# A change to a kernel

A Trainium2 kernel in raw Bass. Each change is traced through the code before it is run; then its result is given, and at the end why.

## The inputs

The reference program's inputs, by name, type and shape:

~~~text
x: float32 [3125, 32]
src: int32 [53125]
dst: int32 [53125]
edge_attr_10: float32 [53125, 10]
edge_attr_16: float32 [53125, 16]
edge_attr_3: float32 [53125, 3]
edge_weight: float32 [53125]
edge_weight1: float32 [53125, 1]
L0_gnn_W1m: float32 [80, 64]
L0_gnn_b1m: float32 [64]
L0_gnn_W2m: float32 [64, 32]
L0_gnn_b2m: float32 [32]
L0_gnn_W1u: float32 [64, 64]
L0_gnn_b1u: float32 [64]
L0_gnn_W2u: float32 [64, 32]
L0_gnn_b2u: float32 [32]
L1_gnn_Wl: float32 [3, 32, 256]
L1_gnn_bl: float32 [3, 256]
L1_gnn_Wr: float32 [3, 32, 256]
L1_gnn_br: float32 [3, 256]
L1_gnn_att: float32 [3, 8, 32]
L1_gnn_conv_bias: float32 [3, 32]
L1_gnn_bn_gamma: float32 [3, 32]
L1_gnn_bn_beta: float32 [3, 32]
L2_gnn_W1: float32 [10, 16]
L2_gnn_W2: float32 [16, 896]
L3_gnn_W1: float32 [3, 32, 32]
L3_gnn_bias1: float32 [32]
L3_gnn_gamma1: float32 [32]
L3_gnn_beta1: float32 [32]
L3_gnn_W2: float32 [3, 32, 32]
L3_gnn_bias2: float32 [32]
L3_gnn_gamma2: float32 [32]
L3_gnn_beta2: float32 [32]
~~~

## The kernel

This version passes the check below. Parts that the changes do not touch are left out, as marked.

~~~python
import concourse.bass as bass
from concourse import mybir
from concourse.alu_op_type import AluOpType as ALU
from contextlib import ExitStack
import itertools
import numpy as np
F32, I32, BF16, U8, F16 = mybir.dt.float32, mybir.dt.int32, mybir.dt.bfloat16, mybir.dt.uint8, mybir.dt.float16
ACT = mybir.ActivationFunctionType
AX = mybir.AxisListType
N, D, E = 3125, 32, 53125
PN, BN = 125, 25
R, J, W = 16, 1, 128
Q, G = 4, 4
C = -(-E // (R * W))
RW = C * W
EP = R * RW
T = R * J
FW = G * W
H = 8
# ... lines 20 to 29 left out
def went(n, back=0):
    return n + 1 + CREDIT - back
def after(eng, sem, count):
    if count > 0:
        eng.wait_ge(sem, count)
class Mem:
    pass
class Step:
# ... lines 38 to 48 left out
    def sb(self, name, shape, dt=F32):
        return self.stack.enter_context(self.nc.sbuf_tensor(f"{self.name}_{name}", shape, dt))
    def ps(self, name, shape, dt=F32):
        return self.stack.enter_context(self.nc.psum_tensor(f"{self.name}_ps_{name}", shape, dt))
    def sems(self, *names):
        made = {n: self.nc.alloc_semaphore(f"{self.name}_{n}") for n in names}
        self.semaphores += made.values()
        return made
    def block(self):
        return self.stack.enter_context(self.nc.Block())
def allocate(nc, ctx, a):
    m = Mem()
    def sb(name, shape, dt):
        return ctx.enter_context(nc.sbuf_tensor(name, shape, dt))
    m.ident = sb("ident", [128, 128], F32)
# ... lines 64 to 67 left out
    m.last = sb("last_edge", [128, BN], I32)
    m.some = sb("some_edges", [PN, BN], F32)
    m.cross_t = sb("crosses", [R - 1, BN, PN], F32)
# ... lines 71 to 76 left out
    m.rows = m.rows_wide[:, :, 0:D]
    m.ones = sb("ones_over_n", [PN, PN], F32)
    m.table = nc.dram_tensor("node_table", [N, D], F32).ap()
# ... lines 80 to 97 left out
def graph_step(nc, m):
    a = m.a
    with Step(nc, "graph") as st:
        sb = st.sb
# ... lines 102 to 131 left out
        ps_t = st.ps("cross", [R - 1, 2, 4, 128], F32)
# ... lines 133 to 175 left out
            def step(ins):
                link(dve, s["chain"], n, ins)
# ... lines 178 to 264 left out
def links_step(nc, m):
    BLOCKS = [(b, min(128, C * T - b)) for b in range(0, C * T, 128)]
    with Step(nc, "links") as st:
        sb = st.sb
        s = st.sems("chain", "ordered", "turned", "copied", "stored")
# ... lines 270 to 272 left out
        ps_t = [st.ps(f"t{v}", [128, len(BLOCKS), W]) for v in range(3)]
# ... lines 274 to 277 left out
            def step(ins):
                link(dve, s["chain"], n, ins)
# ... lines 280 to 309 left out
        def _(sp):
            for v, to in enumerate((m.ew_n, m.grp_n, m.plc_n)):
                rows = to.rearrange("c q (g w) -> (c q g) w", w=W)
# ... lines 313 to 318 left out
        s = st.sems("chain", "var_ready", "std_ready")
# ... lines 320 to 326 left out
            def step(ins):
                link(dve, s["chain"], n, ins)
# ... lines 329 to 376 left out
def collect_step(nc, m, name, sums, rows, to=None):
    with Step(nc, name) as st:
        s = st.sems("chain", "border_loaded", "border_added", "rows_gathered")
        edge = st.sb("edge", [R - 1, D])
        ps_e = st.ps("edge", [PN, 2, 16, D])
# ... lines 382 to 404 left out
            link(dve, s["chain"], n, dve.tensor_tensor(a3, rows[0:PN, :, 0:D], m.some[:, :].unsqueeze(2).broadcast_to([PN, BN, D]), ALU.mult))
            dve.tensor_tensor(a3[:, 0:16, :], a3[:, 0:16, :], ps_e[:, 0, :, :], ALU.add)
            link(dve, s["chain"], n, dve.tensor_tensor(a3[:, 16:BN, :], a3[:, 16:BN, :], ps_e[:, 1, 0:BN - 16, :], ALU.add))
def scan_groups(dve, m, to, new, before, c):
    for g in range(G):
        last = dve.tensor_tensor_scan(to[:, g, :], m.keep[:, g, c * W:(c + 1) * W], new[:, g, :], before[:, g, W - 1:W],
                                      ALU.mult, ALU.add)
# ... lines 412 to 415 left out
def mp_edges_step(nc, m):
# ... lines 417 to 421 left out
    with Step(nc, "mp_edges") as st:
        sb, ps = st.sb, st.ps
# ... lines 424 to 428 left out
        rows = [sb(f"rows{k}", [128, R, D]) for k in range(DEEP)]
# ... lines 430 to 511 left out
        def _(act):
            act.wait_ge(s["w_loaded"], 16 * n_w)
            for t in range(C + 2):
# ... lines 515 to 525 left out
                if 0 <= t - 2 < C:
# ... lines 527 to 533 left out
                    act.activation(ob[c % 2][:, :], ps_s[:, :, :].rearrange("p g n -> p (g n)"), ACT.Copy).then_inc(s["sums_copied"], 1)
        @block.tensor
        def _(pe):
# ... lines 537 to 596 left out
            pe.wait_ge(s["w_loaded"], 16 * n_w)
# ... lines 598 to 611 left out
        def _(dve):
            n = [0]
            parts = [table[:, v, 0:BN * D] for v in range(3)]
# ... lines 615 to 632 left out
            dve.tensor_tensor(parts[2], rest[:, :], parts[1], ALU.subtract).then_inc(s["table_made"], 1)
# ... lines 634 to 656 left out
def mp_update_step(nc, m):
    a = m.a
    GB = 4
    with Step(nc, "mp_update") as st:
        sb = st.sb
        ps = st.ps
        s = st.sems("w_loaded", "joined", "transposed", "copied", "hidden_made", "hidden_ready", "out_made", "added", "bias_added")
        both = sb("both", [PN, BN, 2 * D])
# ... lines 665 to 670 left out
        ps_t = ps("ps_t", [64, 2, GB, 128])
# ... lines 672 to 676 left out
        def _(sp):
            sp.dma_start(w1[:, :], a.W1u).then_inc(s["w_loaded"], 16)
            sp.dma_start(w2[:, :], a.W2u).then_inc(s["w_loaded"], 16)
            sp.dma_start(b1[:, :], a.b1u.unsqueeze(1), allow_slow_non_contiguous=True).then_inc(s["w_loaded"], 16)
            sp.dma_start(b2[:, :], a.b2u.partition_broadcast(PN)).then_inc(s["w_loaded"], 16)
        @block.vector
        def _(dve):
            dve.tensor_copy(both[:, :, 0:D], m.h[:, :].rearrange("p (b f) -> p b f", f=D))
            dve.tensor_copy(both[:, :, D:2 * D], m.agg[:, :].rearrange("p (b f) -> p b f", f=D)).then_inc(s["joined"], 1)
            for g, bs in enumerate(groups):
                dve.wait_ge(s["transposed"], g + 1)
                dve.tensor_copy(bt[:, bs[0]:bs[-1] + 1, :], ps_t[:, g % 2, 0:len(bs), 0:PN]).then_inc(s["copied"], 1)
            dve.wait_ge(s["w_loaded"], 64)
            x3 = m.x[:, :].rearrange("p (b f) -> p b f", f=D)
            dve.tensor_tensor(x3, x3, b2[:, :].unsqueeze(1).broadcast_to([PN, BN, D]), ALU.add).then_inc(s["bias_added"], 1)
# ... lines 692 to 696 left out
        def _(act):
            act.wait_ge(s["w_loaded"], 64)
# ... lines 699 to 704 left out
        def _(pe):
            pe.wait_ge(s["joined"], 1)
            pe.wait_ge(s["w_loaded"], 64)
# ... lines 708 to 729 left out
def bn_dve(dve, s, n, b, y, out, gamma, beta):
    y3 = y[:, :].rearrange("p (b f) -> p b f", f=D)
    o3 = out[:, :].rearrange("p (b f) -> p b f", f=D)
    def over_nodes(turn, to):
        dve.sem_inc(s["stat_in"], 1)
        dve.wait_ge(s["stat_out"], turn)
        dve.tensor_reduce(b["part"][:, 0, :], b["ps"][:, 0, 0:BA * D].rearrange("p (b f) -> p f b", f=D), AX.X, ALU.add)
        link(dve, s["chain"], n, dve.tensor_reduce(
            b["part"][:, 1, :], b["ps"][:, 1, 0:(BN - BA) * D].rearrange("p (b f) -> p f b", f=D), AX.X, ALU.add))
        link(dve, s["chain"], n, dve.tensor_tensor(to[:, :], b["part"][:, 0, :], b["part"][:, 1, :], ALU.add))
    over_nodes(1, b["mean"])
    link(dve, s["chain"], n, dve.tensor_tensor(y3, y3, b["mean"][:, :].unsqueeze(1).broadcast_to([PN, BN, D]), ALU.subtract))
    link(dve, s["chain"], n, dve.tensor_tensor(b["sq"][:, :], y[:, :], y[:, :], ALU.mult))
    over_nodes(2, b["rstd"])
    dve.tensor_scalar(b["rstd"][:, :], b["rstd"][:, :], EPS, None, ALU.add).then_inc(s["bn_var"], 1)
    dve.wait_ge(s["bn_std"], 1)
    link(dve, s["chain"], n, dve.reciprocal(b["rstd"][:, :], b["rstd"][:, :]))
    link(dve, s["chain"], n, dve.tensor_tensor(b["rstd"][:, :], b["rstd"][:, :], gamma[:, :], ALU.mult))
    link(dve, s["chain"], n, dve.tensor_tensor(y3, y3, b["rstd"][:, :].unsqueeze(1).broadcast_to([PN, BN, D]), ALU.mult))
    link(dve, s["chain"], n, dve.tensor_tensor(o3, y3, beta[:, :].unsqueeze(1).broadcast_to([PN, BN, D]), ALU.add))
def bn_pe(pe, m, s, b, y):
    for turn, v in enumerate((y, b["sq"])):
        pe.wait_ge(s["stat_in"], turn + 1)
# ... lines 753 to 755 left out
def bn_act(act, s, b):
    act.wait_ge(s["bn_var"], 1)
    act.activation(b["rstd"][:, :], b["rstd"][:, :], ACT.Sqrt).then_inc(s["bn_std"], 1)
# ... lines 759 to 776 left out
    g.rows = m.rows_wide
# ... lines 778 to 794 left out
    t.ps = st.ps("lb", [128, 1])
    return t
WEIGHT_LOADS = (Q + 2 + 1 + 3, Q + 4)
def load_weights(sp, a, g, t, s, layer):
    for q in range(Q):
        sp.dma_start(g.wl[32 * q:32 * q + 32, :], a.Wl[layer]).then_inc(s["weights_loaded"], 16)
    sp.dma_start(t.att[:, :], a.att[layer].rearrange("h o -> (h o)").partition_broadcast(128)).then_inc(s["weights_loaded"], 16)
    for v, b in enumerate((a.bl[layer].rearrange("(h o) -> h o", h=H), a.br[layer].rearrange("(h o) -> h o", h=H), a.att[layer])):
        sp.dma_start(t.bh[:, v, :], b).then_inc(s["weights_loaded"], 16)
    for half in range(2):
        sp.dma_start(t.attc[:, half:half + 1], a.att[layer].rearrange("(t h) o -> t (h o)", t=2)[half].unsqueeze(1),
                     allow_slow_non_contiguous=True).then_inc(s["weights_loaded"], 16)
def load_other_weights(act, a, g, t, s, layer):
    for q in range(Q):
        act.dma_start(g.wr[32 * q:32 * q + 32, :], a.Wr[layer]).then_inc(s["others_loaded"], 16)
    for side, b in enumerate((a.bl, a.br)):
        for half in range(2):
            act.dma_start(t.bias[:, side, half:half + 1], b[layer, 128 * half:128 * half + 128].unsqueeze(1),
                          allow_slow_non_contiguous=True).then_inc(s["others_loaded"], 16)
def make_weights(dve, g, t, s, step):
# ... lines 815 to 817 left out
    dve.wait_ge(s["weights_loaded"], 16 * WEIGHT_LOADS[0])
    dve.wait_ge(s["others_loaded"], 16 * WEIGHT_LOADS[1])
    step(dve.tensor_tensor(t.bh[:, 0, :], t.bh[:, 0, :], t.bh[:, 1, :], ALU.add))
    step(dve.tensor_tensor(t.bh[:, 0, :], t.bh[:, 0, :], t.bh[:, 2, :], ALU.mult))
    dve.tensor_reduce(t.bh1[:, :], t.bh[:, 0, :], AX.X, ALU.add).then_inc(s["lb_ready"], 1)
    for w, to in ((g.wl, g.lin_s), (g.wr, g.lin_d)):
# ... lines 824 to 828 left out
    for half in range(2):
# ... lines 830 to 834 left out
    dve.wait_ge(s["lb_made"], 1)
    step(dve.tensor_scalar(g.lb[:, :], t.ps[:, :], 0.6, None, ALU.mult))
def gat_prepare_step(nc, m, g):
    with Step(nc, "gat_prepare") as st:
        s = st.sems("ids_loaded", "chain", "flags_ready", "flags_small", "head_ready", "head_t_made", "head_t_copied", "weights_loaded",
# ... lines 840 to 842 left out
        back, head, tail = st.sb("back", [128, RW], U8), st.sb("head", [128, RW], U8), st.sb("tail", [128, RW], U8)
        flags = st.sb("flags", [128, 2, R])
        ps_f = st.ps("flags", [H, 2, R])
# ... lines 846 to 859 left out
            def step(ins):
                link(dve, s["chain"], n, ins)
# ... lines 862 to 890 left out
        def _(pe):
            pe.wait_ge(s["head_ready"], 1)
            pe.transpose(ps_h[:, :], g.of_head[:, :], m.ident[:, :]).then_inc(s["head_t_made"], 1)
            pe.wait_ge(s["flags_ready"], 1)
            pe.matmul(ps_f[:, :, :], g.of_head[:, :], flags[:, :, :], start=True, stop=True).then_inc(s["flags_small"], 1)
            pe.wait_ge(s["head_t_copied"], 1)
            pe.wait_ge(s["lb_ready"], 1)
            pe.matmul(w.ps[:, :], g.of_head_t[:, :], w.bh1[:, :], start=True, stop=True).then_inc(s["lb_made"], 1)
def gat_scores_step(nc, m, g, layer):
# ... lines 900 to 904 left out
    with Step(nc, f"gat_scores{layer}") as st:
        sb, ps = st.sb, st.ps
        s = st.sems("chain", "state_zeroed", *[f"src_rows{k}" for k in range(DEEP)],
# ... lines 908 to 914 left out
        rows = [sb(f"rows{k}", [128, R, D]) for k in range(DEEP)]
# ... lines 916 to 942 left out
        def _(sp):
# ... lines 944 to 948 left out
            def load_groups(n):
                after(sp, s["mask_made"], (n - 1) * G1)
                sp.dma_start(grp[n % 2][:, :], m.grp_n[PERIOD * (n // Q), n % Q, :].partition_broadcast(PN))                  .then_inc(s[f"groups_loaded{n % 2}"], 16)
            def load_places(n):
                c, q, k = PERIOD * (n // Q), n % Q, n % 2
                after(sp, s["selected"], n - 1)
                sp.dma_start(plc[k][:, :], m.plc_n[c, q, :].partition_broadcast(128)).then_inc(s[f"places_loaded{k}"], 16)
# ... lines 956 to 1000 left out
        def _(act):
            def copy_sources(c):
# ... lines 1003 to 1005 left out
                act.activation(xs[c % DEEP][:, :, :], ps_xs[:, :, :], ACT.Copy).then_inc(s["src_copied"], 1)
# ... lines 1007 to 1013 left out
            def raise_(c):
                act.wait_ge(s["args_ready"], c + 1)
                after(act, s["summed"], c - 1)
                act.activation(exps[c % 2][:, :, :], args[c % 2][:, :, :], ACT.Exp).then_inc(s["exps_made"], 1)
# ... lines 1018 to 1051 left out
        def _(pe):
# ... lines 1053 to 1082 left out
            def project(c, half):
                if half == 0:
                    pe.wait_ge(s["src_copied"], c + 1)
                    pe.wait_ge(s["dst_scanned"], c + 1)
                for q in range(Q):
                    after(pe, s["u_bent"], (2 * c + half - 1) * Q + q + 1)
                    pe.matmul(ps_u[q][:, :, :], wl[32 * q:32 * q + 32, 128 * half:128 * half + 128],
                              xs[c % DEEP][32 * q:32 * q + 32, :, :], start=True, stop=False)
                for q in range(Q):
                    pe.matmul(ps_u[q][:, :, :], wr[32 * q:32 * q + 32, 128 * half:128 * half + 128],
                              xd[c % 2][32 * q:32 * q + 32, :, :], start=False, stop=True).then_inc(s["u_made"], 1)
            def logits(c):
                after(pe, s["logits_taken"], c)
                pe.transpose(ps_l[:, W:2 * W], begin[c % DEEP][:, :, :].rearrange("p r h -> p (r h)"), m.ident[:, :]).then_inc(s["own_turned"], 1)
# ... lines 1097 to 1106 left out
            def turn_nodes(v):
                to = (ps_xs, ps_xd)[v]
# ... lines 1109 to 1137 left out
            def own_back(v):
                size = 32 * (-(-len(blocks[v]) // Q))
                pe.wait_ge(s["own_biased"], v + 1)
                pe.transpose(ps_l[0:PN, W:W + size], high[0:size, 0:PN], m.ident[0:size, 0:size]).then_inc(s["own_back"], 1)
# ... lines 1142 to 1165 left out
        def _(dve):
            n = [0]
            def step(ins):
                link(dve, s["chain"], n, ins)
# ... lines 1170 to 1188 left out
            parts = [table[:, v, 0:BN * D] for v in range(3)]
# ... lines 1190 to 1193 left out
            dve.tensor_tensor(parts[2], rest[:, :], parts[1], ALU.subtract).then_inc(s["table_made"], 1)
# ... lines 1195 to 1197 left out
            for v in range(2):
# ... lines 1199 to 1204 left out
                dve.wait_ge(s["own_back"], v + 1)
# ... lines 1206 to 1253 left out
def gat_softmax_step(nc, m, g, layer):
    with Step(nc, f"gat_softmax{layer}") as st:
        sb, ps = st.sb, st.ps
        halves = ((0, RW // 2), (RW // 2, RW))
        s = st.sems("tiny_made", "logs_made", "chain", "ends_ready", "ends_small", "small_ready", "small_raised", "small_summed", "small_logs",
# ... lines 1259 to 1271 left out
        ps_e = ps("ends", [H, 2, R])
# ... lines 1273 to 1275 left out
        def _(pe):
            pe.wait_ge(s["ends_ready"], 1)
            pe.matmul(ps_e[:, :, :], g.of_head[:, :], ends[:, :, :], start=True, stop=True).then_inc(s["ends_small"], 1)
# ... lines 1279 to 1281 left out
        def _(act):
# ... lines 1283 to 1286 left out
            act.activation(arg[:, :, :, :], arg[:, :, :, :], ACT.Exp).then_inc(s["small_raised"], 1)
# ... lines 1288 to 1290 left out
            act.activation(three[:, :, :, :], three[:, :, :, :], ACT.Exp).then_inc(s["both_raised"], 1)
# ... lines 1292 to 1296 left out
            def step(ins):
                link(dve, s["chain"], n, ins)
# ... lines 1299 to 1347 left out
def gat_messages_step(nc, m, g, layer):
# ... lines 1349 to 1351 left out
    PW = 6 * W
    RING = 3
    with Step(nc, f"gat_messages{layer}") as st:
        sb, ps = st.sb, st.ps
        s = st.sems("state_zeroed", *[f"values_loaded{k}" for k in range(DEEP)], "shifted", "alpha_made",
# ... lines 1357 to 1360 left out
        parts = [sb(f"parts{k}", [128, 3, PW], BF16) for k in range(2)]
# ... lines 1362 to 1367 left out
        ps_y = [ps(f"y{q}", [128, FW]) for q in range(Q)]
        ps_a = [ps(f"a{k}", [128, FW]) for k in range(RING)]
        ps_m = ps("m", [128, G, W])
        NT = 2 * Q
# ... lines 1372 to 1390 left out
        def piece_of(c):
            return max(p for p, (first, _) in enumerate(PIECES) if first <= c)
# ... lines 1393 to 1397 left out
        def _(sp):
# ... lines 1399 to 1402 left out
            def move(p):
# ... lines 1404 to 1406 left out
                for part, made in enumerate(("first_made", "second_made", "third_made")):
                    sp.wait_ge(s[made], p + 1)
                    for j in range(G):
                        sp.dma_start(al[k][part * Q * H:(part + 1) * Q * H, j, 0:w], parts[k][32 * j:32 * j + 32, part, 0:w])\
# ... lines 1411 to 1430 left out
        def _(pe):
            def project(c, half):
                if half == 0:
                    pe.wait_ge(s[f"values_loaded{c % DEEP}"], 16 * (c // DEEP + 1))
                for q in range(Q):
                    after(pe, s["y_copied"], (2 * c + half - 1) * Q + q + 1)
                    pe.matmul(ps_y[q][:, :], wl[32 * q:32 * q + 32, 128 * half:128 * half + 128],
                              xs[c % DEEP][32 * q:32 * q + 32, :, :], start=True, stop=True).then_inc(s["y_made"], 1)
            def free_slot(c, x):
# ... lines 1440 to 1444 left out
                if x0 == NT:
                    pe.wait_ge(s["own_copied"], c0 + 1)
# ... lines 1447 to 1460 left out
            def own(c):
                free_slot(c, NT)
                pe.transpose(slot(c, NT)[:, 0:128], g.lse[:, c * W:(c + 1) * W], m.ident[:, :]).then_inc(s["own_turned"], 1)
# ... lines 1464 to 1471 left out
            def sums(c):
                pe.wait_ge(s["scanned"], c + 1)
                free_slot(c + 1, NT + 1 if c + 1 < C else 0)
                to = slot(c + 1, NT + 1 if c + 1 < C else 0)
                for j in range(G):
                    last = pe.transpose(to[:, j * 128:(j + 1) * 128], sc[c % 2][:, j, :], m.ident[:, :])
                last.then_inc(s["sums_turned"], 1)
            project(0, 0)
            for c in range(C):
                for t in range(NT):
# ... lines 1482 to 1484 left out
                    if t == 2:
                        project(c, 1)
                    if t == 5 and c + 1 < C:
                        project(c + 1, 0)
# ... lines 1489 to 1495 left out
        def _(dve):
            def shifted(p):
                w = columns(p)
                dve.tensor_tensor(weights(p), weights(p), g.lse[:, PIECES[p][0] * W:PIECES[p][0] * W + w], ALU.subtract).then_inc(s["shifted"], 1)
            def rest(p):
                k, w = p % 2, columns(p)
                dve.wait_ge(s["first_made"], p + 1)
                dve.tensor_tensor(weights(p), weights(p), parts[k][:, 0, 0:w], ALU.subtract).then_inc(s["rest_made"], 1)
            def third(p):
                k, w = p % 2, columns(p)
                dve.wait_ge(s["second_made"], p + 1)
                dve.tensor_tensor(parts[k][:, 2, 0:w], weights(p), parts[k][:, 1, 0:w], ALU.subtract).then_inc(s["third_made"], 1)
# ... lines 1508 to 1517 left out
            for p in range(2):
                shifted(p)
# ... lines 1520 to 1524 left out
            for c in range(C):
                for p in range(2, len(PIECES)):
                    if c == PIECES[p][0] - 6:
                        shifted(p)
# ... lines 1529 to 1539 left out
        def _(act):
            def raise_(p):
                k, w = p % 2, columns(p)
                act.wait_ge(s["shifted"], p + 1)
                act.activation(weights(p), weights(p), ACT.Exp).then_inc(s["alpha_made"], 1)
                act.wait_ge(s["alpha_made"], p + 1)
                after(act, s[f"parts_moved{k}"], 16 * 3 * G * (p // 2))
                act.activation(parts[k][:, 0, 0:w], weights(p), ACT.Copy).then_inc(s["first_made"], 1)
            def second(p):
                k, w = p % 2, columns(p)
                act.wait_ge(s["rest_made"], p + 1)
                act.activation(parts[k][:, 1, 0:w], weights(p), ACT.Copy).then_inc(s["second_made"], 1)
            def take_y(c, t):
                act.wait_ge(s["y_made"], c * NT + t + 1)
                wait_weighted(act, c - 1, t)
                act.activation(y[t][:, :], ps_y[t % Q][:, :], ACT.Copy).then_inc(s["y_copied"], 1)
            def take_spread(c, t):
                act.wait_ge(s["spread"], c * NT + t + 1)
                after(act, s["weighted_pool"], by_pool(c, t) - NP)
                act.activation(wide[(t >= 6)][:, :], slot(c, t)[:, :], ACT.Copy).then_inc(s["spread_copied"], 1)
            def take_own(c):
                act.wait_ge(s["own_turned"], c + 1)
                after(act, s[f"sums_stored{c % 2}"], 16 * (c // 2))
                act.activation(ob[c % 2][:, :, D:DS], slot(c, NT)[:, 0:128].rearrange("p (r h) -> p r h", h=H), ACT.Copy)\
                   .then_inc(s["own_copied"], 1)
            def take_sums(c):
                act.wait_ge(s["sums_turned"], c + 1)
                act.activation(ob[c % 2][:, :, 0:D], slot(c + 1, NT + 1 if c + 1 < C else 0)[:, :].rearrange("p (r f) -> p r f", f=D), ACT.Copy)\
                   .then_inc(s["sums_copied"], 1)
            for p in range(2):
                raise_(p)
                second(p)
            for t in range(4):
                take_y(0, t)
            for c in range(C):
                for p in range(2, len(PIECES)):
                    if c == PIECES[p][0] - 6:
                        raise_(p)
                    if c == PIECES[p][0] - 5:
                        second(p)
                take_spread(c, 2)
                for t in range(4, NT):
                    take_y(c, t)
                take_spread(c, 6)
                if c + 1 < C:
                    for t in range(4):
                        take_y(c + 1, t)
                take_own(c)
                if c >= 1:
                    take_sums(c - 1)
            take_sums(C - 1)
        @block.gpsimd
        def _(pool):
            for c in range(C):
                for x, t in enumerate((2, 6)):
                    pool.wait_ge(s["spread_copied"], NP * c + x + 1)
                    pool.wait_ge(s["y_copied"], c * NT + t + 1)
                    after(pool, s["heads_added"], 2 * (c - 1) + x + 1)
                    pool.tensor_tensor(wx[t][:, :], wide[x][:, :], y[t][:, :], ALU.mult).then_inc(s["weighted_pool"], 1)
def gat_close_step(nc, m, g, layer):
    a = m.a
    GB = 4
    parts = [list(range(b, min(b + GB, BN))) for b in range(0, BN, GB)]
    K = len(parts)
    more = layer < 2
# ... lines 1605 to 1624 stand in the diff
        block = st.block()
        def blocks_of(k):
            return slice(parts[k][0], parts[k][-1] + 1)
        @block.sync
        def _(sp):
            sp.dma_start(edge[:, :], g.sums[EP - R:EP - 1, 0:D]).then_inc(s["edge_loaded"], 16)
            for to, v in ((bl, a.bl), (cb, a.cb)):
# ... lines 1632 to 1641 stand in the diff
                for b in bs:
                    pool.indirect_dma_start(g.rows[:, b, :], None, g.sums,
                                            bass.IndirectOffsetOnAxis(ap=m.last[:, b:b + 1], axis=0))\
# ... lines 1645 to 1707 stand in the diff
                    last = pe.matmul(ps_s[:, 1, 0:len(parts[k]), :], m.ones[:, :], sq[:, blocks_of(k), :], start=(k == 0), stop=(k == K - 1))
            last.then_inc(s["var_out"], 1)
        @block.vector
        def _(dve):
            n = [0]
            def step(ins):
                link(dve, s["chain"], n, ins)
            h3 = m.h[:, :].rearrange("p (b f) -> p b f", f=D)
            def own_part(k):
                bs, held = blocks_of(k), len(parts[k])
                some = m.some[:, bs].unsqueeze(2)
                dve.wait_ge(s[f"rows_gathered{k}"], 16 * held)
                step(dve.tensor_tensor(alpha[:, bs, :], m.h_self[0:PN, bs, D:DS], g.rows[0:PN, bs, D:DS], ALU.subtract))
                dve.tensor_tensor(alpha[:, bs, :], alpha[:, bs, :], some.broadcast_to([PN, held, H]), ALU.mult).then_inc(s["shifted"], 1)
# ... lines 1722 to 1728 stand in the diff
            def finish(k):
# ... lines 1730 to 1753 stand in the diff
                bs = slice(parts[first][0], parts[end - 1][-1] + 1)
                step(dve.tensor_tensor(y[:, bs, :], y[:, bs, :], mean[:, :].unsqueeze(1).broadcast_to([PN, bs.stop - bs.start, D]),
                                       ALU.subtract))
                dve.tensor_tensor(sq[:, bs, :], y[:, bs, :], y[:, bs, :], ALU.mult).then_inc(s["squared"], 1)
            dve.wait_ge(s["var_out"], 1)
            step(dve.tensor_reduce(rstd[:, :], ps_s[:, 1, :, :].rearrange("p x f -> p f x"), AX.X, ALU.add))
# ... lines 1760 to 1765 stand in the diff
            step(dve.tensor_tensor(h3, y[:, :, :], beta[:, :].unsqueeze(1).broadcast_to(each), ALU.add))
            if not more:
                step(dve.tensor_tensor(m.x[:, :], m.x[:, :], m.h[:, :], ALU.add))
def gat_layers(nc, m):
    with Step(nc, "gat") as st:
        g = gat_memory(nc, st, m)
        gat_prepare_step(nc, m, g)
        norm_step(nc, m, "gat_layernorm")
        for layer in range(3):
            gat_scores_step(nc, m, g, layer)
            gat_softmax_step(nc, m, g, layer)
            gat_messages_step(nc, m, g, layer)
            gat_close_step(nc, m, g, layer)
GAIN, PW_S, PW_V = 1.593, 0.17677669529663687, 0.25
W_SCALE = 2.0 ** 0.5 / 10.0 ** 0.5 / 4.0
GAIN_V = PW_V * W_SCALE
INV_SQRT3 = 0.5773502691896258
SQRT_3_2 = 1.5 ** 0.5
K2 = 16
def equi_edges_step(nc, m):
    a = m.a
    DEEP = 3
    BLOCKS = 6
    V0, VX, VZ, S_, G_ = 0, 1, 3, 4, 5
    PAIRS_OF = 2 * (BLOCKS + 1)
    RING = 3
    with Step(nc, "equi_edges") as st:
        sb, ps = st.sb, st.ps
        s = st.sems("vec_loaded", "w_loaded", "w1_zeroed", "w1_loaded", "chain", "sum_ready", "root_ready", "unit_ready", "sides_made",
                    "w_spread", "w_made", "ones_made", "state_zeroed", *[f"src_rows{k}" for k in range(DEEP)],
                    *[f"starts_loaded{k}" for k in range(DEEP)], *[f"emb_loaded{k}" for k in range(2)],
                    *[f"weights_loaded{k}" for k in range(DEEP)], "dst_turned", "dst_scanned", "src_turned", "src_copied", "unit_spread",
                    "unit_turned", "unit_copied", "inner_made", "g_made", "weighed", "reduced", "h_made", "h_copied", "along_made",
                    "vectors_made", "acted", "normed", "ftr_made", "scanned", "sums_turned", "sums_copied", "sums_stored0",
                    "sums_stored1")
        vec = sb("vec", [128, C * T, 3])
        sq = sb("sq", [128, C * T, 3])
        rt = sb("root", [128, C * T])
# ... lines 1804 to 1814 left out
        rows = [sb(f"rows{k}", [128, R, D]) for k in range(DEEP)]
# ... lines 1816 to 1831 left out
        ps_t = ps("t", [128, FW])
# ... lines 1833 to 1848 left out
        def _(sp):
# ... lines 1850 to 1860 left out
            def load_weights(c):
                k = c % DEEP
                after(sp, s["normed"], c - DEEP + 1)
                for q in range(Q):
                    sp.dma_start(wts[k][32 * q:32 * q + 32, :], m.ew_n[c, q, :].partition_broadcast(32))\
                      .then_inc(s[f"weights_loaded{k}"], 16)
# ... lines 1867 to 1870 left out
            sp.dma_start(wraw[:, :, :], a.W2e.rearrange("u p k o -> u p (k o)")).then_inc(s["w_loaded"], 16)
# ... lines 1872 to 1894 left out
        def _(pool):
# ... lines 1896 to 1898 left out
            for c in range(C):
                after(pool, s["src_turned"], c - DEEP + 1)
                for r in range(R):
                    pool.indirect_dma_start(rows[c % DEEP][:, r, :], None, m.table,
# ... lines 1903 to 1905 left out
        def _(act):
            def spread_unit(c):
                after(act, s["unit_turned"], c - 1)
                act.activation(units[c % 2][:, :, 8:D].rearrange("p r (h i) -> p r h i", i=3),
                               vec[:, c * T:(c + 1) * T, :].unsqueeze(2).broadcast_to([128, T, 8, 3]), ACT.Copy)\
                   .then_inc(s["unit_spread"], 1)
            def copy_sources(c):
                act.wait_ge(s["src_turned"], c + 1)
                after(act, s["g_made"], 2 * BLOCKS * (c - 1))
                act.activation(x[0][c % 2][:, :, :], ps_x[:, :, :], ACT.Copy).then_inc(s["src_copied"], 1)
            def copy_units(c):
                act.wait_ge(s["unit_turned"], c + 1)
                after(act, s["along_made"], c - 1)
                act.activation(nr[c % 2][:, :], ps_x[:, :, :].rearrange("p g w -> p (g w)"), ACT.Copy).then_inc(s["unit_copied"], 1)
# ... lines 1920 to 1925 left out
            def gates(c):
                act.wait_ge(s["reduced"], BLOCKS * (c + 1))
                after(act, s["normed"], c)
                act.activation(act_t[:, :], ps_t[:, :], ACT.Tanh, scale=PW_S * W_SCALE).then_inc(s["acted"], 1)
            def copy_sums(c):
                act.wait_ge(s["sums_turned"], c + 1)
                after(act, s[f"sums_stored{c % 2}"], 16 * (c // 2))
                act.activation(ob[c % 2][:, :], ps_x[:, :, :].rearrange("p g w -> p (g w)"), ACT.Copy).then_inc(s["sums_copied"], 1)
# ... lines 1934 to 1954 left out
        def _(pe):
            def turn_targets(c):
# ... lines 1957 to 1959 left out
                for g in range(G):
                    last = pe.transpose(ps_x[:, g, :], starts[k][:, g * Q:(g + 1) * Q, :].rearrange("p q f -> p (q f)"), m.ident[:, :])
                last.then_inc(s["dst_turned"], 1)
            def turn_sources(c):
# ... lines 1964 to 1966 left out
                for g in range(G):
                    last = pe.transpose(ps_x[:, g, :], rows[k][:, g * Q:(g + 1) * Q, :].rearrange("p q f -> p (q f)"), m.ident[:, :])
                last.then_inc(s["src_turned"], 1)
            def turn_units(c):
                pe.wait_ge(s["unit_spread"], c + 1)
                pe.wait_ge(s["src_copied"], c + 1)
                for g in range(G):
                    last = pe.transpose(ps_x[:, g, :], units[c % 2][:, g * Q:(g + 1) * Q, :].rearrange("p q f -> p (q f)"), m.ident[:, :])
                last.then_inc(s["unit_turned"], 1)
            def turn_sums(c):
# ... lines 1977 to 1980 left out
                for g in range(G):
                    last = pe.transpose(ps_x[:, g, :], sc[c % 2][:, g, :], m.ident[:, :])
# ... lines 1983 to 2030 left out
            for c in range(C):
                more = c + 1 < C
# ... lines 2033 to 2056 left out
        def _(dve):
            n = [0]
            def step(ins):
                link(dve, s["chain"], n, ins)
# ... lines 2061 to 2081 left out
            def along_unit(c):
                dve.wait_ge(s["reduced"], BLOCKS * c + 1)
                dve.tensor_tensor(along[:, :], ps_t[:, :], nr[c % 2][:, :], ALU.mult).then_inc(s["along_made"], 1)
            def vectors(c):
                dve.wait_ge(s["reduced"], BLOCKS * c + VZ + 1)
                dve.wait_ge(s["along_made"], c + 1)
                dve.tensor_tensor(vecs[:, :], ps_t[:, :], along[:, :], ALU.add).then_inc(s["vectors_made"], 1)
            def norm(c):
                dve.wait_ge(s["acted"], c + 1)
                dve.wait_ge(s[f"weights_loaded{c % DEEP}"], 16 * Q * (c // DEEP + 1))
# ... lines 2092 to 2110 left out
            dve.wait_ge(s["w_loaded"], 16)
# ... lines 2112 to 2148 left out
            for c in range(C):
                more = c + 1 < C
# ... lines 2151 to 2182 left out
HOPS = 3
PAIRS = C // 2
def tag_hop_step(nc, m, table, name, x):
    AHEAD = 3
    with Step(nc, name) as st:
        sb, ps = st.sb, st.ps
        s = st.sems("table_stored", "table_made", "part_made", "state_zeroed", "src_rows0", "src_rows1", "rows_weighed",
# ... lines 2190 to 2192 left out
        rows = [sb(f"rows{k}", [128, R, D]) for k in range(2)]
# ... lines 2194 to 2209 left out
        def _(sp):
            sp.dma_start(m.table.rearrange("(p b) f -> p b f", b=BN), x).then_inc(s["table_stored"], 16)
            def load_groups(i):
                after(sp, s["mask_made"], (i - 1) * G1)
                sp.dma_start(grp[i % 2][:, :, :], m.grp_n[2 * i + 1].partition_broadcast(PN)).then_inc(s[f"groups_loaded{i % 2}"], 16)
            def load_places(i):
                after(sp, s["selected"], (i - 1) * Q)
                sp.dma_start(plc[i % 2][:, :, :], m.plc_n[2 * i + 1].partition_broadcast(128)).then_inc(s[f"places_loaded{i % 2}"], 16)
            def load_weights(i):
                after(sp, s["pick_weighed"], i - 1)
                for q in range(Q):
                    sp.dma_start(wts[i % 2][32 * q:32 * q + 32, :], m.ew_n[2 * i + 1, q, :].partition_broadcast(32))\
                      .then_inc(s[f"weights_loaded{i % 2}"], 16)
# ... lines 2223 to 2249 left out
        def _(dve):
            n = [0]
            rest3 = rest[:, :].rearrange("p (b f) -> p b f", f=D)
            parts = [table[:, v, 0:BN * D].rearrange("p (b f) -> p b f", f=D) for v in range(3)]
# ... lines 2254 to 2256 left out
            dve.tensor_tensor(parts[2], rest3, parts[1], ALU.subtract).then_inc(s["table_made"], 1)
# ... lines 2258 to 2281 left out
            for i in range(PAIRS + 1):
# ... lines 2283 to 2302 left out
                if i >= 1:
                    dve.wait_ge(s["reduced"], i)
                    dve.wait_ge(s[f"weights_loaded{k}"], 16 * Q * ((i - 1) // 2 + 1))
# ... lines 2306 to 2359 left out
        def _(act):
            for c in range(C):
                act.wait_ge(s["sums_turned"], c + 1)
                after(act, s[f"sums_stored{c % 2}"], 16 * (c // 2))
                act.activation(ob[c % 2][:, :], ps_s[c % 2][:, :, :].rearrange("p g n -> p (g n)"), ACT.Copy).then_inc(s["sums_copied"], 1)
def tag_mix_step(nc, m, name, hops, weights, bias_in, gamma_in, beta_in, last_layer):
    with Step(nc, name) as st:
        sb, ps = st.sb, st.ps
        s = st.sems("w_loaded", "transposed", "copied", "mixed", *bn_sems())
        b = bn_memory(st)
        w = sb("w", [HOPS * D, D])
        bias, gamma, beta = sb("bias", [PN, D]), sb("gamma", [PN, D]), sb("beta", [PN, D])
# ... lines 2372 to 2374 left out
        ps_t = ps("t", [HOPS * D, 2, 4, 128])
# ... lines 2376 to 2379 left out
        def _(sp):
            sp.dma_start(w[:, :], weights.rearrange("k f o -> (k f) o")).then_inc(s["w_loaded"], 16)
            for to, v in ((bias, bias_in), (gamma, gamma_in), (beta, beta_in)):
                sp.dma_start(to[:, :], v.partition_broadcast(PN)).then_inc(s["w_loaded"], 16)
        @block.tensor
        def _(pe):
# ... lines 2386 to 2391 left out
            pe.wait_ge(s["w_loaded"], 64)
# ... lines 2393 to 2402 left out
        def _(dve):
            n = [0]
            def step(ins):
                link(dve, s["chain"], n, ins)
            for t, bs in enumerate(groups):
                dve.wait_ge(s["transposed"], t + 1)
                dve.tensor_copy(ht[:, bs[0]:bs[-1] + 1, :], ps_t[:, t % 2, 0:len(bs), 0:PN]).then_inc(s["copied"], 1)
            dve.wait_ge(s["w_loaded"], 64)
# ... lines 2411 to 2442 left out
def store_step(nc, m, out):
    with Step(nc, "store") as st:
        s = st.sems("out_stored")
# ... lines 2446 to 2503 left out
~~~

## The check

Each version is built for the chip and then run in the instruction-level simulator with its race detector on. The run must end, and the outputs must be finite and agree with the reference within bounds. A version can fail by a data race, a semaphore race, a deadlock, NaN or inf, wrong values, a read of memory that it has not written, or a refusal by the build. The simulator fills memory that was never written with NaN and refuses most reads of bytes that still belong to an earlier tile.

## Change 1, to the kernel above

~~~diff
--- before.py
+++ after.py
@@ -1605,20 +1605,21 @@
     HALVES = ((0, 3), (3, K))
     with Step(nc, f"gat_close{layer}") as st:
         sb, ps = st.sb, st.ps
-        s = st.sems("edge_loaded", "w_loaded", *[f"rows_gathered{k}" for k in range(K)], "zero_made", "chain", "shifted", "own_made",
-                    "own_weighed", "own_turned", "own_copied", "own_used", "y_ready", "mean_out", "squared", "var_out", "bn_var", "bn_std",
-                    "weights_loaded", "others_loaded", "lb_ready", "lb_made")
+        s = st.sems("edge_loaded", "w_loaded", "norm_loaded", *[f"rows_gathered{k}" for k in range(K)], "chain", "shifted", "own_made",
+                    "own_weighed", "own_turned", "own_copied", "own_projected", "back_copied", "own_back", "y_ready", "mean_out", "squared",
+                    "var_out", "bn_var", "bn_std", "weights_loaded", "others_loaded", "lb_ready", "lb_made")
         edge = sb("edge", [R - 1, D])
-        zero = sb("zero", [1, GB * D])
         bl = sb("bl", [PN, H * D])
         blm, cb, gamma, beta = sb("bl_mean", [PN, D]), sb("conv_bias", [PN, D]), sb("gamma", [PN, D]), sb("beta", [PN, D])
         wo = sb("wl_own", [128, 2, D])
         alpha = sb("alpha", [PN, BN, H])
         own = [sb(f"own{k}", [PN, GB, H, D]) for k in range(2)]
-        own_t = [sb(f"own_t{k}", [128, 2 * GB, 128]) for k in range(2)]
+        own_t = [sb(f"own_t{k}", [128, 2, GB, PN]) for k in range(2)]
+        own_f = [sb(f"own_f{k}", [128, PN]) for k in range(2)]
         y, sq = sb("y", [PN, BN, D]), sb("sq", [PN, BN, D])
         mean, rstd = sb("mean", [PN, D]), sb("rstd", [PN, D])
-        ps_t = [ps(f"t{k}", [128, 2 * GB, 128]) for k in range(2)]
+        ps_t = [ps(f"t{half}", [128, GB, 128]) for half in range(2)]
+        ps_f = [ps(f"f{k}", [128, 128]) for k in range(2)]
         ps_y = [ps(f"y{k}", [PN, GB, D]) for k in range(2)]
         ps_s = ps("stats", [PN, 2, GB, D])
         w = weights_memory(st)
@@ -1632,10 +1633,10 @@
                 sp.dma_start(to[:, :], v[layer].partition_broadcast(PN)).then_inc(s["w_loaded"], 16)
             for h in range(4):
                 sp.dma_start(wo[32 * h:32 * h + 32, :, :], a.Wl[layer].rearrange("d (t h f) -> h d t f", t=2, h=4)[h]).then_inc(s["w_loaded"], 16)
-            for to, v in ((gamma, a.bng), (beta, a.bnb)):
-                sp.dma_start(to[:, :], v[layer].partition_broadcast(PN)).then_inc(s["w_loaded"], 16)
             if more:
                 load_weights(sp, a, g, w, s, layer + 1)
+            for to, v in ((gamma, a.bng), (beta, a.bnb)):
+                sp.dma_start(to[:, :], v[layer].partition_broadcast(PN)).then_inc(s["norm_loaded"], 16)
         @block.gpsimd
         def _(pool):
             for k, bs in enumerate(parts):
@@ -1645,63 +1646,79 @@
                         .then_inc(s[f"rows_gathered{k}"], 16)
         @block.scalar
         def _(act):
+            def raise_(k):
+                act.wait_ge(s["shifted"], k + 1)
+                act.activation(alpha[:, blocks_of(k), :], alpha[:, blocks_of(k), :], ACT.Exp).then_inc(s["own_made"], 1)
             def copy_own(k):
-                n = 2 * len(parts[k])
-                act.wait_ge(s["own_turned"], k + 1)
-                after(act, s["own_used"], k - 1)
-                act.activation(own_t[k % 2][:, 0:n, 0:PN], ps_t[k % 2][:, 0:n, 0:PN], ACT.Copy).then_inc(s["own_copied"], 1)
+                held = len(parts[k])
+                after(act, s["own_projected"], k - 1)
+                for half in range(2):
+                    act.wait_ge(s["own_turned"], 2 * k + half + 1)
+                    act.activation(own_t[k % 2][:, half, 0:held, :], ps_t[half][:, 0:held, 0:PN], ACT.Copy).then_inc(s["own_copied"], 1)
+            def copy_back(k):
+                rows = len(parts[k]) * D
+                act.wait_ge(s["own_projected"], k + 1)
+                after(act, s["own_back"], k - 1)
+                act.activation(own_f[k % 2][0:rows, :], ps_f[k % 2][0:rows, 0:PN], ACT.Copy).then_inc(s["back_copied"], 1)
             if more:
                 load_other_weights(act, a, g, w, s, layer + 1)
+            raise_(0)
             for k in range(K):
-                act.wait_ge(s["shifted"], k + 1)
-                act.activation(alpha[:, blocks_of(k), :], alpha[:, blocks_of(k), :], ACT.Exp).then_inc(s["own_made"], 1)
+                if k + 1 < K:
+                    raise_(k + 1)
+                copy_own(k)
                 if k >= 1:
-                    copy_own(k - 1)
-            copy_own(K - 1)
+                    copy_back(k - 1)
+            copy_back(K - 1)
             act.wait_ge(s["bn_var"], 1)
             act.activation(rstd[:, :], rstd[:, :], ACT.Sqrt).then_inc(s["bn_std"], 1)
         @block.tensor
         def _(pe):
             def turn(k):
                 pe.wait_ge(s["own_weighed"], k + 1)
-                after(pe, s["own_copied"], k - 1)
-                for x in range(len(parts[k])):
-                    for half in range(2):
-                        last = pe.transpose(ps_t[k % 2][:, 2 * x + half, 0:PN],
+                for half in range(2):
+                    after(pe, s["own_copied"], 2 * (k - 1) + half + 1)
+                    for x in range(len(parts[k])):
+                        last = pe.transpose(ps_t[half][:, x, 0:PN],
                                             own[k % 2][:, x, 4 * half:4 * half + 4, :].rearrange("p h f -> p (h f)"), m.ident[0:PN, 0:PN])
-                last.then_inc(s["own_turned"], 1)
-            def add(k):
+                    last.then_inc(s["own_turned"], 1)
+            def project(k):
+                pe.wait_ge(s["own_copied"], 2 * k + 2)
+                after(pe, s["back_copied"], k - 1)
+                for half in range(2):
+                    for x in range(len(parts[k])):
+                        last = pe.matmul(ps_f[k % 2][32 * x:32 * x + 32, 0:PN], wo[:, half, :], own_t[k % 2][:, half, x, :],
+                                         start=(half == 0), stop=(half == 1))
+                last.then_inc(s["own_projected"], 1)
+            def back(k):
                 held = len(parts[k])
+                pe.wait_ge(s["back_copied"], k + 1)
                 after(pe, s["y_ready"], k - 1)
-                pe.matmul(ps_y[k % 2][:, 0:held, :], zero[:, 0:PN], zero[:, 0:held * D], start=True, stop=False)
+                pe.matmul(ps_y[k % 2][:, 0:held, :], own_f[k % 2][0:32 * held, :], m.ident[0:32 * held, 0:32 * held], start=True, stop=False)
                 for x, b in enumerate(parts[k]):
-                    pe.matmul(ps_y[k % 2][:, x, :], m.cross_t[:, b, :], edge[:, :], start=False, stop=False)
-                pe.wait_ge(s["own_copied"], k + 1)
-                for x in range(held):
-                    for half in range(2):
-                        last = pe.matmul(ps_y[k % 2][:, x, :], own_t[k % 2][:, 2 * x + half, 0:PN], wo[:, half, :],
-                                         start=False, stop=(half == 1 and x == held - 1))
-                last.then_inc(s["own_used"], 1)
+                    last = pe.matmul(ps_y[k % 2][:, x, :], m.cross_t[:, b, :], edge[:, :], start=False, stop=(x == held - 1))
+                last.then_inc(s["own_back"], 1)
             def sum_up(k):
                 pe.wait_ge(s["y_ready"], k + 1)
                 last = pe.matmul(ps_s[:, 0, 0:len(parts[k]), :], m.ones[:, :], y[:, blocks_of(k), :], start=(k == 0), stop=(k == K - 1))
                 if k == K - 1:
                     last.then_inc(s["mean_out"], 1)
-            pe.wait_ge(s["zero_made"], 1)
             pe.wait_ge(s["edge_loaded"], 16)
-            pe.wait_ge(s["w_loaded"], 16 * 8)
-            for k in range(K):
-                turn(k)
-                if k >= 1:
-                    add(k - 1)
-                if k >= 2:
-                    sum_up(k - 2)
-                if k == 1 and more:
+            pe.wait_ge(s["w_loaded"], 16 * 6)
+            for k in range(K + 2):
+                if k < K:
+                    turn(k)
+                if 0 <= k - 2:
+                    back(k - 2)
+                if 0 <= k - 1 < K:
+                    project(k - 1)
+                if k == 2 and more:
                     pe.wait_ge(s["lb_ready"], 1)
                     pe.matmul(w.ps[:, :], g.of_head_t[:, :], w.bh1[:, :], start=True, stop=True).then_inc(s["lb_made"], 1)
-            add(K - 1)
-            sum_up(K - 2)
-            sum_up(K - 1)
+                if k >= 4:
+                    sum_up(k - 4)
+            for k in range(K - 2, K):
+                sum_up(k)
             for first, end in HALVES:
                 pe.wait_ge(s["squared"], 1 + (first > 0))
                 for k in range(first, end):
@@ -1722,7 +1739,7 @@
                 step(dve.tensor_tensor(y[:, bs, :], g.rows[0:PN, bs, 0:D], some.broadcast_to([PN, held, D]), ALU.mult))
                 dve.tensor_tensor(y[:, bs, :], y[:, bs, :], blm[:, :].unsqueeze(1).broadcast_to([PN, held, D]), ALU.add)
                 dve.wait_ge(s["own_made"], k + 1)
-                after(dve, s["own_turned"], k - 1)
+                after(dve, s["own_turned"], 2 * (k - 1))
                 each = [PN, held, H, D]
                 dve.tensor_tensor(own[k % 2][:, 0:held, :, :], h3[:, bs, :].unsqueeze(2).broadcast_to(each),
                                   alpha[:, bs, :].unsqueeze(3).broadcast_to(each), ALU.mult).then_inc(s["own_weighed"], 1)
@@ -1730,24 +1747,24 @@
                 held = len(parts[k])
                 yk = y[:, blocks_of(k), :]
                 dve.wait_ge(s["own_weighed"], k + 1)
-                dve.wait_ge(s["own_used"], k + 1)
+                dve.wait_ge(s["own_back"], k + 1)
                 step(dve.tensor_tensor(yk, yk, ps_y[k % 2][:, 0:held, :], ALU.add))
                 if more:
                     step(dve.scalar_tensor_tensor(yk, yk, 0.01, yk, ALU.mult, ALU.max))
                 dve.tensor_tensor(yk, yk, h3[:, blocks_of(k), :], ALU.add).then_inc(s["y_ready"], 1)
-            dve.memset(zero[:, :], 0.0).then_inc(s["zero_made"], 1)
-            dve.wait_ge(s["w_loaded"], 16 * 8)
+            dve.wait_ge(s["w_loaded"], 16 * 6)
             step(dve.tensor_reduce(blm[:, :], bl[:, :].rearrange("p (h f) -> p f h", f=D), AX.X, ALU.add))
             step(dve.tensor_scalar(blm[:, :], blm[:, :], 1.0 / H, None, ALU.mult))
             step(dve.tensor_tensor(blm[:, :], blm[:, :], cb[:, :], ALU.add))
             step(dve.tensor_scalar(wo[:, :, :], wo[:, :, :], 1.0 / H, None, ALU.mult))
             for k in range(K):
                 own_part(k)
-                if k >= 1:
-                    finish(k - 1)
-                if k == 1 and more:
+                if k >= 3:
+                    finish(k - 3)
+                if k == 2 and more:
                     make_weights(dve, g, w, s, step)
-            finish(K - 1)
+            for k in range(K - 3, K):
+                finish(k)
             dve.wait_ge(s["mean_out"], 1)
             step(dve.tensor_reduce(mean[:, :], ps_s[:, 0, :, :].rearrange("p x f -> p f x"), AX.X, ALU.add))
             for first, end in HALVES:
@@ -1760,6 +1777,7 @@
             dve.tensor_scalar(rstd[:, :], rstd[:, :], EPS, None, ALU.add).then_inc(s["bn_var"], 1)
             dve.wait_ge(s["bn_std"], 1)
             step(dve.reciprocal(rstd[:, :], rstd[:, :]))
+            dve.wait_ge(s["norm_loaded"], 32)
             step(dve.tensor_tensor(rstd[:, :], rstd[:, :], gamma[:, :], ALU.mult))
             each = [PN, BN, D]
             step(dve.tensor_tensor(y[:, :, :], y[:, :, :], rstd[:, :].unsqueeze(1).broadcast_to(each), ALU.mult))
~~~

### Trace

1. The hunks, in order.
   - Semaphores: `zero_made` and `own_used` go; `norm_loaded`, `own_projected`, `back_copied` and `own_back` come.
   - Buffers: `zero` goes. `own_t` becomes [128,2,GB,PN], `own_f` x2 [128,PN] is new, `ps_t` becomes one tensor per half, and `ps_f` x2 is new.
   - SP: gamma and beta move behind `load_weights` and onto `norm_loaded`.
   - ACT: `raise_`, a two-half `copy_own`, and `copy_back`.
   - PE: `turn` per half, `project` into `ps_f`, `back` into `ps_y`; a loop of K+2.
   - DVE: `own_turned` is counted double, `finish` lags by three, `make_weights` now stands at k == 2, and there is a `norm_loaded` wait.

2. Sizes. BN = 25 and GB = 4 give K = 7 parts, the last with one block. `own_t` goes from 4096 to 4000 bytes twice, `own_f` adds 500 twice, and `zero` frees 512: net +296 bytes. The SBUF total cannot be formed from the printed lines; the growth is small. In PSUM, `ps_t` took 4 KiB twice, four banks; with y0, y1, stats and lb at one bank each that made eight. Now t0, t1, f0, f1, y0, y1, stats and lb at one bank each are again eight. Could they be packed into shared banks instead? y0, y1 and stats were already written by PE beside DVE reads of a neighbour, with `start=True` on each; that passed, which fits whole-bank allocation. The allocator itself is not printed.

3. `project`: is each operand legal and does accumulation hold? lhsT `wo[:, half, :]` is [128,32], rhs `own_t[k % 2][:, half, x, :]` is [128,125], and the output is `ps_f[k % 2][32 * x:32 * x + 32, 0:PN]` at partitions 0, 32, 64, 96. All four are legal column tiles. The order is half 0 for x = 0..3, each `start=True`, then half 1 for x = 0..3 without start. Four groups are thus open in one bank. Does the start of x = 1 clear the bits of x = 0? The Trainium skill (PSUM) gives the zero region as the bank times only the 32-partition quadrants written, so groups in different quadrants are independent. Half 1 therefore adds on set bits. The increment sits on the last matmul only; the skill's TensorE page states that matmuls complete in program order, concurrent tiles included, so it covers all eight.

4. `back`: `own_f[0:32*held, :]` as lhsT is [128,125] and the identity [128,128], so the output is [125,128], viewed as `ps_y[:, 0:held, :]`. Column 32x+f is feature f of block x, which is what `project` put on partition 32x+f. The removed zero matmul used the same 2-D rhs with this 3-D output. For k = 6, held = 1: rows 0:32 of `own_f` were copied from `ps_f` rows 0:32, which `project(6)` wrote with x = 0 only. The start matmul sets the bits of columns 0..32*held, and the cross matmuls add there. Nothing unwritten is read.

5. `turn` and `copy_own` counts. `own_turned` rises twice per part. `copy_own(k)` waits 2k+1, then 2k+2. `turn(k)` waits `own_copied` at 2(k-1)+half+1: k = 0 gives -1 and 0, no wait; k = 1 gives 1 and 2, the copies of part 0's halves; k = 6 gives 11 and 12. PE writing t0 while ACT reads t1 touches two banks. On DVE, `after(dve, s["own_turned"], 2 * (k - 1))` for k = 2 is 2, both halves of turn(0), so `own[0]` is free; for k = 6 it is 10, turn(4).

6. Ring reuse.
   - `own_t[k%2]`: `after(act, s["own_projected"], k - 1)` means project(k-2) has finished.
   - `ps_f[k%2]`: `after(pe, s["back_copied"], k - 1)` means copy_back(k-2) has finished.
   - `own_f[k%2]`: `after(act, s["own_back"], k - 1)` means back(k-2) has finished.
   - `ps_y[k%2]`: `after(pe, s["y_ready"], k - 1)` means finish(k-2) has read it.

   Each count belongs to one engine, incremented in order.

7. Does the pipeline close into a cycle? First trips: ACT runs raise_(0), raise_(1), copy_own(0). DVE own_part(0) raises `shifted`, gets `own_made`, raises `own_weighed`; own_part(1) follows. PE k=0 turns part 0; k=1 turns part 1 and projects 0 (own_copied 2). ACT k=1: raise_(2), copy_own(1), copy_back(0). DVE own_part(2) needs own_turned 2, already met, then enters `make_weights`, which waits for `lb_made`. PE k=2: turn(2) has own_weighed 3; back(0) needs back_copied 1; project(1) needs own_copied 4; none needs `finish`. PE then takes `lb_ready` and gives `lb_made`. No cycle here.

8. Middle trip, PE k = 4: turn(4) needs own_part(4), which DVE reaches after finish(0) (own_back 1, from PE k=2). back(2) needs y_ready 1 and copy_back(2) at ACT k=3; that ACT trip needs raise_(4), hence `shifted` 5, raised early in own_part(4) before any wait on ACT. project(3) needs own_copied 8. sum_up(0) needs y_ready 1. All stand earlier.

9. Tail. DVE k=6 does finish(3), then finish 4, 5, 6. PE k=7: back(5) needs y_ready 4, project(6), sum_up(3) needs y_ready 4. ACT's copy_back(6) needs project(6) and own_back 5 (PE k=6). PE k=8: back(6) needs y_ready 5 = finish(4), whose own_back 5 came at PE k=6; sum_up(4) needs the same. Then sum_up(5), sum_up(6). Indices 0..6 each occur once, so `mean_out` fires.

10. Loads. `w_loaded` now counts bl, cb and four `wo` slices: six, matching both waits of 16*6. `norm_loaded` reaches 32 from two loads, and DVE waits for 32 before the gamma product and the later beta add. Does PE read `wo` before DVE scales it? The scaling is a `step` ahead of own_part(0), and project(0) stands behind turn's wait on `own_weighed`. The body of `link` is left out.

11. Removed waits: `zero_made` guarded only `zero`. `own_used` guarded `own_t` reuse and `ps_y` reads; `own_projected` and `own_back` take those duties. `finish(k)` still waits `own_weighed` k+1 for its `y` add. DVE queue neighbours: finish(k-3) touches other blocks of `y` than own_part(k), so no unsynchronised overlap is introduced.

12. Weighing. No fault was found. The riskiest new access is the four interleaved accumulations in one `ps_f` bank; the slice `32 * x:32 * x + 32`, one quadrant each, closes it. The residual doubt is the unprinted allocator and the SBUF total. The forecast is that the check will be passed.

Verdict before the run: it passes the check (chance of passing: 88 in 100).

### Result

The version passed the check.

## Why change 1 passed

A near version failed with a data race:

~~~text
PsumBankConflict: PSUM bank conflict (core 0): PE WRITE(gat_close0_ps_y) and the earlier DVE READ(gat_close0_ps_y) both use PSUM bank 5, partitions 0-31, and nothing orders them: the earlier instruction is DVE instruction #1678 and engine PE is only synchronized with DVE instructions through #1677.
Prior Instruction I-16374 : DVE TensorTensor wait:S[gat_close0_own_back]>=1 out=[dt.float32@gat_close0_y_set:[[800, 125], [1, 128]]] in=[dt.float32@gat_close0_y_set:[[800, 125], [1, 128]], dt.float32@gat_close0_ps_y_set:[[256, 125], [1, 128]]] op=AluOpType.add  update:S[gat_close0_chain]++1
[cut]
~~~

From that version to this one (the hunks that bear on the fault; 6 others are left out):

~~~diff
--- before.py
+++ after.py
@@ -1619,8 +1619,7 @@
         y, sq = sb("y", [PN, BN, D]), sb("sq", [PN, BN, D])
         mean, rstd = sb("mean", [PN, D]), sb("rstd", [PN, D])
-        ps_e = ps("edge", [PN, 2, 16, D])
         ps_t = [ps(f"t{half}", [128, GB, 128]) for half in range(2)]
-        ps_f = ps("f", [128, 2, 128])
-        ps_y = ps("y", [PN, 2, GB, D])
+        ps_f = [ps(f"f{k}", [128, 128]) for k in range(2)]
+        ps_y = [ps(f"y{k}", [PN, GB, D]) for k in range(2)]
         ps_s = ps("stats", [PN, 2, GB, D])
         w = weights_memory(st)
@@ -1696,6 +1695,8 @@
                 pe.wait_ge(s["back_copied"], k + 1)
                 after(pe, s["y_ready"], k - 1)
-                pe.transpose(ps_y[:, k % 2, 0:held, :].rearrange("p b f -> p (b f)"), own_f[k % 2][0:32 * held, :], m.ident[0:32 * held, 0:32 * held])\
-                  .then_inc(s["own_back"], 1)
+                pe.matmul(ps_y[k % 2][:, 0:held, :], own_f[k % 2][0:32 * held, :], m.ident[0:32 * held, 0:32 * held], start=True, stop=False)
+                for x, b in enumerate(parts[k]):
+                    last = pe.matmul(ps_y[k % 2][:, x, :], m.cross_t[:, b, :], edge[:, :], start=False, stop=(x == held - 1))
+                last.then_inc(s["own_back"], 1)
             def sum_up(k):
                 pe.wait_ge(s["y_ready"], k + 1)
@@ -1752,5 +1749,5 @@
                 dve.wait_ge(s["own_weighed"], k + 1)
                 dve.wait_ge(s["own_back"], k + 1)
-                step(dve.tensor_tensor(yk, yk, ps_y[:, k % 2, 0:held, :], ALU.add))
+                step(dve.tensor_tensor(yk, yk, ps_y[k % 2][:, 0:held, :], ALU.add))
                 if more:
                     step(dve.scalar_tensor_tensor(yk, yk, 0.01, yk, ALU.mult, ALU.max))
~~~

The tightest place is the two-slot PSUM ring behind `back` and `finish`. On `finish`, `back(k)` waits only `after(pe, s["y_ready"], k - 1)`, so `finish(k-2)` is done, but `back(k)` may write while DVE still reads `ps_y` in `finish(k-1)`. That is legal only if the two slots lie in different banks. Here `ps_y = [ps(f"y{k}", [PN, GB, D]) for k in range(2)]` gives two tensors, and the race-checked run found no conflict between them.

The near version had `ps_y = ps("y", [PN, 2, GB, D])`: 2 x 4 x 32 x 4 = 1024 bytes, so both slots fit one 2 KiB bank. Its message names a DVE add waiting on `own_back` >= 1, which is `finish(0)` reading `ps_y`, and a PE write to `ps_y` in bank 5, partitions 0-31, unordered. The writer is likely `back(1)`, whose `y_ready` count is 0 and so adds no wait. The columns were disjoint; the bank was not.

The deciding rule is the Trainium skill's PSUM page: two engines must be ordered per bank and quadrant, not per address. The message applies the same rule.

`ps_f` was packed alike, also 1024 bytes, and PE's `project` has the same distance-two wait on ACT's `copy_back` (`back_copied`), but PE issues `back(k-1)` ahead of `project(k)`, and that one's wait for `back_copied` at k already covers `copy_back(k-1)`; the printed part of the message does not name that pair, and it is now split too.

On a chip. No chip run of this version is shown, and a pass in the simulator leaves that open.

The trace in hindsight. The forecast was right. Steps 2 and 6 together decided it: one bank each for y0 and y1, and ring waits that reach back two parts. The recount agrees: +296 bytes of SBUF per partition, eight banks before and after, `own_turned` 10 at k = 6, `w_loaded` six loads. Step 2 rested the bank separation on an unprinted allocator and on the old y0 and y1 pair having passed; the result settles that for this layout. The SBUF total left open in step 2 is settled as well, since the build accepted it. Step 12 named the `ps_f` quadrants as the riskiest access, while the near version broke on the bank shared by the two `ps_y` slots.

To carry over. When a PSUM double buffer's wait reaches back two uses, check that its two slots are in different banks: one tensor with a slot dimension that fits 2 KiB lets one engine write the bank another is reading.
